# Start of the VectorE program: the scratch instruction that follows the memset of `tz` now takes its input from a PSUM bank

A Trainium2 kernel in raw Bass, reviewed for correctness before it was run.

## The reference

~~~python
import numpy as np
import jax
import jax.numpy as jnp
def _softmax(x, axis=-1):
    return jax.nn.softmax(x, axis=axis)
def _gelu(x):
    return jax.nn.gelu(x, approximate=True)
def _silu(x):
    return jax.nn.silu(x)
def _sigmoid(x):
    return jax.nn.sigmoid(x)
def _layernorm(x, axis=-1, eps=1e-05):
    m = jnp.mean(x, axis=axis, keepdims=True)
    v = jnp.var(x, axis=axis, keepdims=True)
    return (x - m) / jnp.sqrt(v + eps)
def _scatter_add(tgt, idx, src, axis=0):
    return tgt.at[idx].add(src)
def _segment_sum(src, seg, n):
    return jax.ops.segment_sum(src, seg, n)
kernel_name = 'mk_sandwich_d2_jaxref_r8_ad9cd8'
def setup_inputs(seed: int=0):
    np.random.seed(seed)
    _w = jnp.asarray
    def _L0_attn_setup():
        import jax, jax.numpy as jnp
        import numpy as np
        B, S, E, H = (4, 512, 128, 16)
        D = E // H
        def _phi(x):
            return jax.nn.elu(x) + 1.0
        key = jax.random.key(seed)
        k1, k2, k3 = jax.random.split(key, 3)
        x = jax.random.normal(k1, (B, S, E), dtype=jnp.float32)
        W_qkv = jax.random.normal(k2, (E, 3 * E), dtype=jnp.float32) * E ** (-0.5)
        b_qkv = jnp.zeros((3 * E,), dtype=jnp.float32)
        W_proj = jax.random.normal(k3, (E, E), dtype=jnp.float32) * E ** (-0.5)
        b_proj = jnp.zeros((E,), dtype=jnp.float32)
        return {'x': x, 'W_qkv': W_qkv, 'b_qkv': b_qkv, 'W_proj': W_proj, 'b_proj': b_proj}
    _L0_attn_in = _L0_attn_setup()
    def _L0_ffn_setup():
        import jax, jax.numpy as jnp
        import numpy as np
        B, S, D_MODEL, D_FF, E, R, TOP_K = (4, 256, 128, 512, 8, 16, 2)
        key = jax.random.key(seed)
        ks = jax.random.split(key, 9)
        sd = 1.0 / np.sqrt(D_MODEL)
        return {'hidden_states': jax.random.normal(ks[0], (B, S, D_MODEL), jnp.float32), 'wi': jax.random.normal(ks[1], (D_FF, D_MODEL), jnp.float32) * sd, 'bi': jax.random.normal(ks[2], (D_FF,), jnp.float32) * 0.01, 'wo': jax.random.normal(ks[3], (D_MODEL, D_FF), jnp.float32) * (1.0 / np.sqrt(D_FF)), 'bo': jax.random.normal(ks[4], (D_MODEL,), jnp.float32) * 0.01, 'lora_A': jax.random.normal(ks[5], (E, R, D_MODEL), jnp.float32) * sd, 'lora_B': jax.random.normal(ks[6], (E, D_FF, R), jnp.float32) * 0.02, 'gate_w': jax.random.normal(ks[7], (E, D_MODEL), jnp.float32) * sd, 'gate_b': jax.random.normal(ks[8], (E,), jnp.float32) * 0.01}
    _L0_ffn_in = _L0_ffn_setup()
    def _L1_attn_setup():
        import jax, jax.numpy as jnp
        import numpy as np
        B, N, DIM = (2, 256, 128)
        H, DH = (16, 64)
        M = 16
        K = 64
        SCALE = DH ** (-0.5)
        NEG_INF = -jnp.inf
        key = jax.random.key(seed)
        ks = jax.random.split(key, 9)
        s = 0.02
        return {'x': jax.random.normal(ks[0], (B, N, DIM), jnp.float32), 'Wq': jax.random.normal(ks[1], (DIM, H * DH), jnp.float32) * s, 'Wkv': jax.random.normal(ks[2], (DIM, 2 * H * DH), jnp.float32) * s, 'Wo': jax.random.normal(ks[3], (H * DH, DIM), jnp.float32) * s, 'bo': jnp.zeros((DIM,), jnp.float32), 'pre_proj': jax.random.normal(ks[4], (H, H), jnp.float32), 'post_proj': jax.random.normal(ks[5], (H, H), jnp.float32), 'mem_k': jax.random.normal(ks[6], (H, M, DH), jnp.float32), 'mem_v': jax.random.normal(ks[7], (H, M, DH), jnp.float32)}
    _L1_attn_in = _L1_attn_setup()
    def _L1_ffn_setup():
        import jax, jax.numpy as jnp
        import numpy as np
        H = 128
        I = 256
        E = 8
        B, S = (2, 512)
        EPS = 1e-05
        INIT = 0.02
        def _layernorm(x, w, b):
            mu = jnp.mean(x, axis=-1, keepdims=True)
            var = jnp.mean(jnp.square(x - mu), axis=-1, keepdims=True)
            return (x - mu) * jax.lax.rsqrt(var + EPS) * w + b
        key = jax.random.key(seed)
        ks = jax.random.split(key, 9)
        return {'hidden_states': jax.random.normal(ks[0], (B, S, H), jnp.float32), 'ln_w': jnp.ones((H,), jnp.float32), 'ln_b': jnp.zeros((H,), jnp.float32), 'router_w': jax.random.normal(ks[1], (H, E), jnp.float32) * INIT, 'gate_w': jax.random.normal(ks[2], (E, H, I), jnp.float32) * INIT, 'up_w': jax.random.normal(ks[3], (E, H, I), jnp.float32) * INIT, 'down_w': jax.random.normal(ks[4], (E, I, H), jnp.float32) * INIT, 'sh_gate': jax.random.normal(ks[5], (H, I), jnp.float32) * INIT, 'sh_up': jax.random.normal(ks[6], (H, I), jnp.float32) * INIT, 'sh_down': jax.random.normal(ks[7], (I, H), jnp.float32) * INIT}
    _L1_ffn_in = _L1_ffn_setup()
    _d = {'L0_attn_x': _L0_attn_in['x'], 'L0_attn_W_qkv': _L0_attn_in['W_qkv'], 'L0_attn_b_qkv': _L0_attn_in['b_qkv'], 'L0_attn_W_proj': _L0_attn_in['W_proj'], 'L0_attn_b_proj': _L0_attn_in['b_proj'], 'L0_ffn_wi': _L0_ffn_in['wi'], 'L0_ffn_bi': _L0_ffn_in['bi'], 'L0_ffn_wo': _L0_ffn_in['wo'], 'L0_ffn_bo': _L0_ffn_in['bo'], 'L0_ffn_lora_A': _L0_ffn_in['lora_A'], 'L0_ffn_lora_B': _L0_ffn_in['lora_B'], 'L0_ffn_gate_w': _L0_ffn_in['gate_w'], 'L0_ffn_gate_b': _L0_ffn_in['gate_b'], 'L1_attn_Wq': _L1_attn_in['Wq'], 'L1_attn_Wkv': _L1_attn_in['Wkv'], 'L1_attn_Wo': _L1_attn_in['Wo'], 'L1_attn_bo': _L1_attn_in['bo'], 'L1_attn_pre_proj': _L1_attn_in['pre_proj'], 'L1_attn_post_proj': _L1_attn_in['post_proj'], 'L1_attn_mem_k': _L1_attn_in['mem_k'], 'L1_attn_mem_v': _L1_attn_in['mem_v'], 'L1_ffn_ln_w': _L1_ffn_in['ln_w'], 'L1_ffn_ln_b': _L1_ffn_in['ln_b'], 'L1_ffn_router_w': _L1_ffn_in['router_w'], 'L1_ffn_gate_w': _L1_ffn_in['gate_w'], 'L1_ffn_up_w': _L1_ffn_in['up_w'], 'L1_ffn_down_w': _L1_ffn_in['down_w'], 'L1_ffn_sh_gate': _L1_ffn_in['sh_gate'], 'L1_ffn_sh_up': _L1_ffn_in['sh_up'], 'L1_ffn_sh_down': _L1_ffn_in['sh_down']}
    _x0 = _d['L0_attn_x']
    _d['L0_attn_x'] = jax.random.normal(jax.random.fold_in(jax.random.key(seed), 1), (1, 2048, 128), dtype=_x0.dtype)
    del _x0
    return _d
def reference(L0_attn_x, L0_attn_W_qkv, L0_attn_b_qkv, L0_attn_W_proj, L0_attn_b_proj, L0_ffn_wi, L0_ffn_bi, L0_ffn_wo, L0_ffn_bo, L0_ffn_lora_A, L0_ffn_lora_B, L0_ffn_gate_w, L0_ffn_gate_b, L1_attn_Wq, L1_attn_Wkv, L1_attn_Wo, L1_attn_bo, L1_attn_pre_proj, L1_attn_post_proj, L1_attn_mem_k, L1_attn_mem_v, L1_ffn_ln_w, L1_ffn_ln_b, L1_ffn_router_w, L1_ffn_gate_w, L1_ffn_up_w, L1_ffn_down_w, L1_ffn_sh_gate, L1_ffn_sh_up, L1_ffn_sh_down):
    def _L0_attn_ref(x, W_qkv, b_qkv, W_proj, b_proj):
        import jax, jax.numpy as jnp
        import numpy as np
        B, S, E, H = (4, 512, 128, 16)
        D = E // H
        def _phi(x):
            return jax.nn.elu(x) + 1.0
        b, s, _ = x.shape
        qkv = (x @ W_qkv + b_qkv).reshape(b, s, 3, H, D)
        q, k, v = (qkv[:, :, 0], qkv[:, :, 1], qkv[:, :, 2])
        pq, pk = (_phi(q), _phi(k))
        kv = jnp.einsum('bshd,bshm->bhmd', pk, v)
        z = 1.0 / (jnp.einsum('bshd,bhd->bsh', pq, pk.sum(axis=1)) + 1e-06)
        attn = jnp.einsum('bshd,bhmd,bsh->bshm', pq, kv, z)
        attn = attn.reshape(b, s, H * D)
        _proj = attn @ W_proj + b_proj
        return attn
    def _L0_ffn_ref(hidden_states, wi, bi, wo, bo, lora_A, lora_B, gate_w, gate_b):
        import jax, jax.numpy as jnp
        import numpy as np
        B, S, D_MODEL, D_FF, E, R, TOP_K = (4, 256, 128, 512, 8, 16, 2)
        logits = jnp.einsum('bsd,ed->bse', hidden_states, gate_w) + gate_b
        scores = jax.nn.softmax(logits, axis=-1)
        top_v, top_i = jax.lax.top_k(scores, TOP_K)
        val_sum = top_v.sum(axis=-1)
        out = jnp.zeros_like(hidden_states)
        for e in range(E):
            count = (top_i == e).sum(axis=-1).astype(hidden_states.dtype)
            gate = count * val_sum
            inter = jnp.einsum('bsd,fd->bsf', hidden_states, wi) + bi + jnp.einsum('bsr,fr->bsf', jnp.einsum('bsd,rd->bsr', hidden_states, lora_A[e]), lora_B[e])
            h = jax.nn.relu(inter)
            expert_out = jnp.einsum('bsf,df->bsd', h, wo) + bo
            out = out + gate[..., None] * expert_out
        return out
    def _L1_attn_ref(x, Wq, Wkv, Wo, bo, pre_proj, post_proj, mem_k, mem_v):
        import jax, jax.numpy as jnp
        import numpy as np
        B, N, DIM = (2, 256, 128)
        H, DH = (16, 64)
        M = 16
        K = 64
        SCALE = DH ** (-0.5)
        NEG_INF = -jnp.inf
        b, n, _ = x.shape
        q = (x @ Wq).reshape(b, n, H, DH).transpose(0, 2, 1, 3)
        kv = x @ Wkv
        k, v = jnp.split(kv, 2, axis=-1)
        k = k.reshape(b, n, H, DH).transpose(0, 2, 1, 3)
        v = v.reshape(b, n, H, DH).transpose(0, 2, 1, 3)
        k = jnp.concatenate([jnp.broadcast_to(mem_k, (b, H, M, DH)), k], axis=2)
        v = jnp.concatenate([jnp.broadcast_to(mem_v, (b, H, M, DH)), v], axis=2)
        j = n + M
        dots = jnp.einsum('bhid,bhjd->bhij', q, k) * SCALE
        dots = jnp.einsum('bhij,hk->bkij', dots, pre_proj)
        causal = jnp.triu(jnp.ones((n, j), bool), j - n + 1)
        dots = jnp.where(causal, NEG_INF, dots)
        topk_vals = jax.lax.top_k(dots, K)[0]
        thresh = topk_vals[..., -1:]
        dots = jnp.where(dots < thresh, NEG_INF, dots)
        attn = jax.nn.softmax(dots, axis=-1)
        out = jnp.einsum('bhij,bhjd->bhid', attn, v)
        out = out.transpose(0, 2, 1, 3).reshape(b, n, H * DH)
        return out @ Wo + bo
    def _L1_ffn_ref(hidden_states, ln_w, ln_b, router_w, gate_w, up_w, down_w, sh_gate, sh_up, sh_down):
        import jax, jax.numpy as jnp
        import numpy as np
        H = 128
        I = 256
        E = 8
        B, S = (2, 512)
        EPS = 1e-05
        INIT = 0.02
        def _layernorm(x, w, b):
            mu = jnp.mean(x, axis=-1, keepdims=True)
            var = jnp.mean(jnp.square(x - mu), axis=-1, keepdims=True)
            return (x - mu) * jax.lax.rsqrt(var + EPS) * w + b
        b, s, h = hidden_states.shape
        normed = _layernorm(hidden_states, ln_w, ln_b)
        xf = normed.reshape(-1, h)
        logits = xf @ router_w
        top_idx = jnp.argmax(logits, axis=-1)
        top_score = jax.nn.sigmoid(jnp.max(logits, axis=-1))
        def body(acc, ew):
            g, u, d, e = ew
            w = jnp.where(top_idx == e, top_score, 0.0)[:, None]
            xe = xf * w
            hmid = jax.nn.silu(xe @ g) * (xe @ u)
            return (acc + hmid @ d, None)
        routed, _ = jax.lax.scan(body, jnp.zeros_like(xf), (gate_w, up_w, down_w, jnp.arange(E)))
        shared = jax.nn.silu(xf @ sh_gate) * (xf @ sh_up) @ sh_down
        moe_out = (routed + shared).reshape(b, s, h)
        return hidden_states + moe_out
    x = L0_attn_x
    x = x + _layernorm(_L0_attn_ref(_layernorm(x, axis=-1), L0_attn_W_qkv, L0_attn_b_qkv, L0_attn_W_proj, L0_attn_b_proj), axis=-1)
    x = x + _layernorm(_L0_ffn_ref(_layernorm(x, axis=-1), L0_ffn_wi, L0_ffn_bi, L0_ffn_wo, L0_ffn_bo, L0_ffn_lora_A, L0_ffn_lora_B, L0_ffn_gate_w, L0_ffn_gate_b), axis=-1)
    x = x + _layernorm(_L1_attn_ref(_layernorm(x, axis=-1), L1_attn_Wq, L1_attn_Wkv, L1_attn_Wo, L1_attn_bo, L1_attn_pre_proj, L1_attn_post_proj, L1_attn_mem_k, L1_attn_mem_v), axis=-1)
    x = x + _layernorm(_L1_ffn_ref(_layernorm(x, axis=-1), L1_ffn_ln_w, L1_ffn_ln_b, L1_ffn_router_w, L1_ffn_gate_w, L1_ffn_up_w, L1_ffn_down_w, L1_ffn_sh_gate, L1_ffn_sh_up, L1_ffn_sh_down), axis=-1)
    return x
_drawn_inputs = setup_inputs
def setup_inputs(seed=0):
    import zlib
    import numpy as np
    out = dict(_drawn_inputs(seed))
    spreads = {'L0_attn_b_qkv': (0.0, 0.1),
     'L0_attn_b_proj': (0.0, 0.1),
     'L1_attn_bo': (0.0, 0.1),
     'L1_ffn_ln_w': (1.0, 0.6),
     'L1_ffn_ln_b': (0.0, 0.8)}
    factors = {'L0_ffn_bi': 7.699,
     'L0_ffn_bo': 5.639,
     'L0_ffn_gate_b': 26.596,
     'L1_ffn_router_w': 8.0,
     'L1_ffn_gate_w': 8.0,
     'L1_ffn_up_w': 8.0,
     'L1_ffn_down_w': 8.0,
     'L1_ffn_sh_gate': 8.0,
     'L1_ffn_sh_up': 8.0,
     'L1_ffn_sh_down': 8.0}
    for name, (base, spread) in spreads.items():
        noise = np.random.default_rng([zlib.crc32(name.encode()), seed]).standard_normal(out[name].shape)
        drawn = base * np.exp(spread * noise) if base else spread * noise
        out[name] = jnp.asarray(drawn.astype(out[name].dtype))
    for name, factor in factors.items():
        out[name] = (out[name] * factor).astype(out[name].dtype)
    return out
~~~

## The kernel before

This version passed the check below.

Parts that the change does not touch are left out, as marked.

~~~python
from contextlib import ExitStack
import concourse.bass as bass
from concourse import mybir
ALU = mybir.AluOpType
ACT = mybir.ActivationFunctionType
AX = mybir.AxisListType
F32 = mybir.dt.float32
P = 128
TOK = 2048
NT = TOK // P
E0 = 8
FF = 512
H1, DH, MEM, TOPK = 16, 64, 16, 64
INNER = H1 * DH
UNITS = NT * H1
WIDE = MEM + TOK
FI = 256
EPS = 1e-5
LOW = 2.0 ** -30
NS, NA = 5, 4
SC = 1024
BIG_ = 2.0 ** 90
NEAR = 2.0 ** -22
FIRST_FAST = H1
CH = 16
HALF = 2.0 ** 23
CUT = 56
_INS = ['L0_attn_x', 'L0_attn_W_qkv', 'L0_attn_b_qkv', 'L0_ffn_wi', 'L0_ffn_bi', 'L0_ffn_wo', 'L0_ffn_bo',
# ... lines 29 to 100 left out
def build(nc, out, x, Wqkv, bqkv, wi, bi, wo, bo0, loraA, loraB, gate_w, gate_b, Wq, Wkv, Wo, bo1, pre, mem_k, mem_v,
          ln_w, ln_b, router_w, gw1, uw1, dw1, shg, shu, shd):
    fills, ffills = plan_fills(), plan_ffn1()
    with ExitStack() as ctx:
        def sb(name, shape, dt=F32):
            return ctx.enter_context(nc.sbuf_tensor(name, shape, dt))
        def sem(name):
            return ctx.enter_context(nc.semaphore(name))
        Xw = sb("Xw", [P, WIDE])
        X = Xw[:, 0:TOK].rearrange("p (t c) -> p t c", t=NT)
        Y = sb("Y", [P, NT, P])
        hT = sb("hT", [P, TOK])
        BIG = sb("BIG", [P, NT * INNER])
        SA = sb("SA", [P, (NS + NA - 1) * WIDE])
        G = sb("G", [P, H1, P])
        Mk = sb("Mk", [P, H1 * MEM])
        qT = sb("qT", [P, H1, P])
        PT = sb("PT", [P, 4, 512])
# ... lines 119 to 122 left out
        O = sb("O", [P, INNER])
        OT = sb("OT", [P, 8, P])
# ... lines 125 to 141 left out
        rden = sb("rden", [P, 2, H1])
        tz = SA[:, 12000:12512]
        tb = sb("tb", [P, 16], mybir.dt.bfloat16)
        s_tz = ctx.enter_context(nc.semaphore("s_tz"))
        ident = sb("ident", [P, P])
# ... lines 147 to 173 left out
        V = BIG[:, :].rearrange("p (t c) -> p t c", t=NT)
# ... lines 175 to 192 left out
        S = [SA[:, n * WIDE:(n + 1) * WIDE] for n in range(NS)]
        A = [SA[:, (NS + n) * WIDE:(NS + n + 1) * WIDE] for n in range(NA - 1)] + [Xw[:, :]]
# ... lines 195 to 203 left out
        XS = BIG[:, 6144:8192].rearrange("p (t c) -> p t c", t=NT)
        WkS = BIG[:, 4096:4096 + 8192].rearrange("p (r c k n) -> p r c k n", r=2, c=8, k=4)
        banks = [ctx.enter_context(nc.psum_tensor(f"bank{n}", [P, 2, 512] if n < 4 and n % 2 == 0 else [P, 512], F32))
                 for n in (0, 2, 4, 5, 6, 7)]
        bank = [banks[0][:, 0, :], banks[0][:, 1, :], banks[1][:, 0, :], banks[1][:, 1, :],
                banks[2][:, :], banks[3][:, :], banks[4][:, :], banks[5][:, :]]
        score = [banks[0][:, :, :].rearrange("p a b -> p (a b)"), banks[1][:, :, :].rearrange("p a b -> p (a b)")]
# ... lines 211 to 345 left out
        def _(act):
            acts = [0]
            def link(ins):
                acts[0] += 1
                ins.then_inc(s_act, 1)
                act.wait_ge(s_act, acts[0])
            def drain(name, dst, func=ACT.Copy, src=lambda b: b, **kw):
                n = fills.index(name)
                act.wait_ge(s_fill, n + 1)
                act.activation(dst, src(bank[n % 8]), func, **kw).then_inc(s_drain_a, 1)
            def sqrt(n):
                act.wait_ge(s_var, n)
# ... lines 358 to 387 left out
            act.wait_ge(s_fill, n + 1)
            act.activation(lAT, bank[n % 8][:, 0:P], ACT.Copy)
            act.activation(gwT[:, :], bank[n % 8][:, P:P + E0], ACT.Copy).then_inc(s_drain_a, 1)
            sqrt(3)
            for b in range(4):
# ... lines 393 to 430 left out
            def turned(first, count):
                for n in range(first, first + count):
                    kind, v, c = pieces[n]
                    act.wait_ge(s_tfill, n + 1)
                    src = bank[4 + n % 2]
                    if kind == "p":
                        w = min(512, P * (v // H1 + 1) - 512 * c)
# ... lines 438 to 477 left out
            def fdrain(name, dst, func=ACT.Copy, **kw):
                n = ffills.index(name)
                act.wait_ge(s_ffill, n + 1)
                act.activation(dst, bank[n % 8], func, **kw).then_inc(s_fdrain_a, 1)
            sqrt(6)
            sqrt(7)
# ... lines 484 to 500 left out
        def _(pe):
            def open_fill(name):
                n = fills.index(name)
                if n >= 8:
                    m = n - 8
                    pe.wait_ge(s_drain_a if fills.engine[m] == "act" else s_drain_v, fills.drained(m))
                return bank[n % 8]
            def turn_rows(which, count, src):
                pe.wait_ge(s_rows, count)
# ... lines 510 to 606 left out
            k = open_fill("memscore")
            pe.wait_ge(s_mkS, 1)
            for c in range(8):
                last = pe.matmul(k[:, 0:H1 * MEM], WqT[:, c, :], mkS[:, c].rearrange("p k m -> p (k m)"),
                                 start=(c == 0), stop=(c == 7))
            last.then_inc(s_fill, 1)
            for g in range(4):
                k = open_fill(("G", g))
                pe.wait_ge(s_WkS, g + 1)
                for c in range(8):
                    last = pe.matmul(k, WqT[:, c, :], WkS[:, g % 2, c].rearrange("p k n -> p (k n)"),
                                     start=(c == 0), stop=(c == 7))
                last.then_inc(s_fill, 1)
            turn_rows(("h", 2), 3, Y)
            pe.wait_ge(s_drain_a, fills.drained(fills.index(("h", 2, 3))))
            for t in range(NT):
                for b in range(2):
                    k = open_fill(("v", t, b))
                    pe.matmul(k, hT[:, P * t:P * t + P], Wv_sb[:, 512 * b:512 * b + 512], start=True, stop=True)\
                        .then_inc(s_fill, 1)
            pe.wait_ge(s_drain_a, fills.engine.count("act"))
            pe.wait_ge(s_drain_v, fills.engine.count("dve"))
            pe.wait_ge(s_mv, 16 * H1)
            def scores(u):
                t, h = divmod(u, H1)
                if h == 0:
                    if u:
                        pe.wait_ge(s_sdrain, sbase[u])
                    for g in range(2):
                        for i in range(8):
                            last = pe.matmul(score[g][:, P * i:P * i + P], G[:, 8 * g + i, :], hT[:, P * t:P * t + P],
                                             start=True, stop=True)
                        last.then_inc(s_qfill, 1)
                    pe.wait_ge(s_qT, 2 * t + 2)
                n = wide(t)
                for c in range(-(-n // 512)):
                    slot = sbase[u] + c // 2
                    if c % 2 == 0 and slot - 2 >= sbase[u - h]:
                        pe.wait_ge(s_sdrain, slot - 1)
                    a, b = 512 * c, min(512 * c + 512, n)
                    to = score[slot % 2][:, a - SC * (c // 2):b - SC * (c // 2)]
                    d0 = max(a, n - P)
                    masked = d0 < b
                    if c == 0:
                        pe.matmul(to[:, 0:MEM], hT[:, P * t:P * t + P], Mk[:, MEM * h:MEM * h + MEM], start=True, stop=False,
                                  skip_group_check=True)
                        last = pe.matmul(to[:, MEM:], qT[:, h, :], hT[:, 0:b - MEM], start=False, stop=not masked,
                                         skip_group_check=True)
                    else:
                        last = pe.matmul(to, qT[:, h, :], hT[:, a - MEM:b - MEM], start=True, stop=not masked,
                                         skip_group_check=True)
                    if masked:
                        last = pe.matmul(to[:, d0 - a:b - a], ident[:, :], cmask[:, d0 - (n - P):b - (n - P)], start=False,
                                         stop=True, skip_group_check=True)
                    if c % 2 or b == n:
                        last.then_inc(s_sfill, 1)
            def values(u):
                t, h = divmod(u, H1)
                pe.wait_ge(s_prob, u + 1)
                acc_bank = bank[6 + h // 8]
                if h % 8 == 0 and t:
                    pe.wait_ge(s_O, 2 * t - 1 + h // 8)
                n0 = tbase[u]
                np_ = -(-(t + 1) // 4)
                def turn(c):
                    n = n0 + c
                    if n >= 2:
                        pe.wait_ge(s_tdrain, n - 1)
                    blocks = min(4, t + 1 - 4 * c)
                    for i in range(blocks):
                        j = 4 * c + i
                        last = pe.transpose(bank[4 + n % 2][:, P * i:P * i + P],
                                            A[u % NA][:, MEM + P * j:MEM + P * j + P], ident[:, :])
                    last.then_inc(s_tfill, 1)
                def product(c):
                    n = n0 + c
                    pe.wait_ge(s_tdrain, n + 1)
                    blocks = min(4, t + 1 - 4 * c)
                    for i in range(blocks):
                        j = 4 * c + i
                        last = pe.matmul(acc_bank[:, DH * (h % 8):DH * (h % 8) + DH], PT[:, pcount[n] % 4, P * i:P * i + P],
                                         V[:, j, DH * h:DH * h + DH], start=(j == 0 and h % 8 == 0), stop=False,
                                         skip_group_check=True)
                    last.then_inc(s_pv, 1)
                turn(0)
                for c in range(np_):
                    if c + 1 < np_:
                        turn(c + 1)
                    product(c)
                if h % 8 == 7:
                    g = h // 8
                    n = tbase["m", u // 8]
                    pe.wait_ge(s_tdrain, n - 1)
                    pe.wait_ge(s_pm, u + 1)
                    pe.transpose(bank[4 + n % 2][:, 0:P], Pm[:, 8 * g:8 * g + 8, :].rearrange("p h m -> p (h m)"),
                                 ident[:, :]).then_inc(s_tfill, 1)
                    pe.wait_ge(s_tdrain, n + 1)
                    pe.matmul(acc_bank, PmT[:, g, :], mvd[:, g, :], start=False, stop=True, skip_group_check=True)\
                        .then_inc(s_half, 1)
                for v in ([t - 1] if h == 3 and t else []) + ([t] if u == UNITS - 1 else []):
                    n = tbase["o", v]
                    pe.wait_ge(s_O, 2 * v + 2)
                    for g in range(2):
                        pe.wait_ge(s_tdrain, n + g - 1)
                        for i in range(4):
                            last = pe.transpose(bank[4 + (n + g) % 2][:, P * i:P * i + P],
                                                O[:, P * (4 * g + i):P * (4 * g + i) + P], ident[:, :])
                        last.then_inc(s_tfill, 1)
                    pe.wait_ge(s_tdrain, n + 2)
                    y = bank[4 + (n + 2) % 2][:, 0:P]
                    for i in range(8):
                        pe.matmul(y, OT[:, i, :], Wo_sb[:, i, :], start=(i == 0), stop=False)
                    pe.matmul(y, onerow[:, :], rows[:, 392:520], start=False, stop=True).then_inc(s_tfill, 1)
            for s in range(-2, UNITS + 3):
                if s + 2 < UNITS:
                    scores(s + 2)
                if 0 <= s - 3 < UNITS:
                    values(s - 3)
            def open_ffill(name):
                n = ffills.index(name)
                if n >= 8:
                    m = n - 8
                    pe.wait_ge(s_fdrain_a if ffills.engine[m] == "act" else s_fdrain_v, ffills.drained(m))
                return bank[n % 8]
            pe.wait_ge(s_tdrain, len(pieces))
            pe.wait_ge(s_rows, 4)
            for b in range(4):
                k = open_ffill(("xf", b))
                for i in range(4):
                    last = pe.transpose(k[:, P * i:P * i + P], N1[:, 4 * b + i, :], ident[:, :])
                last.then_inc(s_ffill, 1)
            pe.wait_ge(s_fdrain_a, 4)
            pe.wait_ge(s_ln, 48)
            k = open_ffill("logit1")
            for t in range(NT):
                last = pe.matmul(k[:, E0 * t:E0 * t + E0], hT[:, P * t:P * t + P], rw_sb[:, :], start=True, stop=True)
            last.then_inc(s_ffill, 1)
            pe.wait_ge(s_rows, 5)
            for b in range(4):
                k = open_ffill(("xs", b))
                for i in range(4):
                    last = pe.transpose(k[:, P * i:P * i + P], XS[:, 4 * b + i, :], ident[:, :])
                last.then_inc(s_ffill, 1)
            pe.wait_ge(s_fdrain_a, 8)
            pe.wait_ge(s_wf, 16 * 6)
            def up(n):
                e, b = divmod(n, 4)
                src = (xsT if e < E0 else hT[:, :])[:, 512 * b:512 * b + 512]
                for i in range(2):
                    for kind, w in (("g", gw_sb), ("u", uw_sb)):
                        k = open_ffill((kind, e, b, i))
                        pe.matmul(k, w[:, e, P * i:P * i + P], src, start=True, stop=True).then_inc(s_ffill, 1)
            def down(n):
                e, b = divmod(n, 4)
                pe.wait_ge(s_fdrain_v, ffills.drained(ffills.index(("u", e, b, 1))))
                k = open_ffill(("d", e, b))
                for i in range(4):
                    for c in range(2):
                        last = pe.matmul(k[:, P * i:P * i + P], hm[:, n % 4, c, P * i:P * i + P], dw_sb[:, e, c, :],
                                         start=(c == 0), stop=(c == 1))
                last.then_inc(s_ffill, 1)
            up(0)
            for n in range(4 * (E0 + 1)):
                if n + 1 < 4 * (E0 + 1):
                    up(n + 1)
                down(n)
        @block.vector
        def _(dve):
            done = [0]
            def mark(ins):
                done[0] += 1
                ins.then_inc(s_dve, 1)
            def link(ins):
                mark(ins)
                dve.wait_ge(s_dve, done[0])
            norms = [0]
            def normalize(src, dst):
                norms[0] += 1
                for t in range(NT):
                    mark(dve.bn_stats(st6[:, t, :], src[:, t, :]))
                dve.wait_ge(s_dve, done[0])
                for t in range(NT):
                    mark(dve.bn_aggr(mv[:, t, :], st6[:, t, :]))
                dve.wait_ge(s_dve, done[0])
                dve.tensor_scalar(mv[:, :, 1], mv[:, :, 1], EPS, None, ALU.add).then_inc(s_var, 1)
                dve.wait_ge(s_std, norms[0])
                link(dve.reciprocal(rstd[:, :], std[:, :]))
                for t in range(NT):
                    mark(dve.tensor_scalar(dst[:, t, :], src[:, t, :], mv[:, t, 0:1], rstd[:, t:t + 1],
                                           ALU.subtract, ALU.mult))
                dve.wait_ge(s_dve, done[0])
            def drained(name):
                n = fills.index(name)
                dve.wait_ge(s_fill, n + 1)
                return bank[n % 8]
            def bc(ap, n):
                return ap.unsqueeze(len(ap.shape)).to_broadcast(list(ap.shape) + [n])
            T1r = T1.rearrange("p (t c) -> p t c", t=NT)
            dve.memset(tz[:, :], 0.25).then_inc(s_tz, 1)
            dve.wait_ge(s_tz, 1)
            link(dve.tensor_scalar(tb[:, 0:16], tz[:, 0:16], tz[:, 0:1], -2.0, ALU.is_lt, ALU.mult))
            dve.wait_ge(s_x, 16)
            normalize(X, Y)
            dve.sem_inc(s_rows, 1)
            for b in range(4):
                k = drained(("q", b))
                dve.tensor_scalar(pqT[:, 512 * b:512 * b + 512], k, bcol[:, 0:1], None, ALU.add).then_inc(s_drain_v, 1)
            keys = kvr[:, :, 0:P]
            dve.wait_ge(s_drain_a, fills.drained(fills.index(("kv", 7))))
            dve.tensor_scalar(T1r, keys, 0.0, None, ALU.min).then_inc(s_phi_in, 1)
            dve.wait_ge(s_drain_v, 4)
            dve.tensor_scalar(T2, pqT, 0.0, None, ALU.min).then_inc(s_phi_in, 1)
            dve.wait_ge(s_phi, 1)
            dve.scalar_tensor_tensor(out=keys, in0=keys, scalar=0.0, in1=T1r, op0=ALU.max, op1=ALU.add).then_inc(s_pk, 1)
            dve.wait_ge(s_phi, 2)
            dve.scalar_tensor_tensor(out=pqT, in0=pqT, scalar=0.0, in1=T2, op0=ALU.max, op1=ALU.add).then_inc(s_pq, 1)
            k = drained("kvsum")
            dve.wait_ge(s_const, 3 + 2 * E0 + 3)
            mark(dve.tensor_tensor(kvm[:, 0:P], k[:, 0:P], bdm[:, :], ALU.mult))
            dve.tensor_copy(ksum, k[:, P:P + 1]).then_inc(s_drain_v, 1)
            dve.wait_ge(s_drain_v, 5)
            dve.wait_ge(s_dve, done[0])
            dve.tensor_scalar(kvm[:, P:P + 16], bdm[:, :].rearrange("p (b m) -> p b m", b=16)[:, :, 0], ksum, None,
                              ALU.mult).then_inc(s_kvm, 1)
            for b in range(8):
                k = drained(("att", b)).rearrange("p (t c) -> p t c", t=2)
                d = sm[:, 0:4, :].rearrange("p a t -> p (a t)")[:, 0:32].rearrange("p (t h) -> p t h", t=2)
                link(dve.tensor_scalar(d, k[:, :, P:P + 16], 1e-6, None, ALU.add))
                link(dve.reciprocal(d, d))
                dve.tensor_tensor(Y[:, 2 * b:2 * b + 2, :].rearrange("p t (h m) -> p t h m", h=16),
                                  k[:, :, 0:P].rearrange("p t (h m) -> p t h m", h=16), bc(d, 8), ALU.mult)\
                    .then_inc(s_drain_v, 1)
                dve.wait_ge(s_drain_v, 6 + b)
            normalize(Y, T1r)
            link(dve.tensor_tensor(X[:, :, :], X[:, :, :], T1r, ALU.add))
            normalize(X, Y)
            dve.sem_inc(s_rows, 1)
            k = drained("logit0")
            L, oh1, oh2, tmp = rt[:, 0], rt[:, 1], rt[:, 2], rt[:, 3]
            dve.tensor_copy(L.rearrange("p t e -> p (t e)"), k[:, 0:NT * E0]).then_inc(s_drain_v, 1)
            dve.wait_ge(s_drain_v, fills.drained(fills.index("logit0")))
            link(dve.tensor_reduce(sm[:, 0, :], L, AX.X, ALU.max))
            dve.tensor_tensor(L, L, bc(sm[:, 0, :], E0), ALU.subtract).then_inc(s_logit, 1)
            dve.wait_ge(s_exp, 1)
            link(dve.tensor_reduce(sm[:, 1, :], L, AX.X, ALU.add))
            dve.wait_ge(s_const, 3 + 2 * E0 + 3)
            def first_max(values, best, onehot):
                link(dve.tensor_reduce(best, values, AX.X, ALU.max))
                link(dve.tensor_tensor(tmp, values, bc(best, E0), ALU.is_equal))
                link(dve.tensor_tensor(tmp, tmp, rank8[:, :, :], ALU.mult))
                link(dve.tensor_reduce(sm[:, 7, :], tmp, AX.X, ALU.max))
                link(dve.tensor_tensor(onehot, tmp, bc(sm[:, 7, :], E0), ALU.is_equal))
            first_max(L, sm[:, 2, :], oh1)
            link(dve.scalar_tensor_tensor(out=L, in0=oh1, scalar=-2.0, in1=L, op0=ALU.mult, op1=ALU.add))
            first_max(L, sm[:, 3, :], oh2)
            link(dve.tensor_tensor(sm[:, 2, :], sm[:, 2, :], sm[:, 3, :], ALU.add))
            link(dve.reciprocal(sm[:, 1, :], sm[:, 1, :]))
            link(dve.tensor_tensor(sm[:, 2, :], sm[:, 2, :], sm[:, 1, :], ALU.mult))
            for n in range(2):
                for b in range(4):
                    k = drained(("lowrank", b)).rearrange("p (t e r) -> p t e r", t=4, e=E0)
                    ins = dve.tensor_tensor(pick[:, n, 4 * b:4 * b + 4, :].rearrange("p t (e r) -> p t e r", e=E0), k,
                                            bc((oh1, oh2)[n][:, 4 * b:4 * b + 4, :], MEM), ALU.mult)
                    if n == 1:
                        ins.then_inc(s_drain_v, 1)
                    else:
                        mark(ins)
                dve.wait_ge(s_dve, done[0])
                if n:
                    dve.wait_ge(s_drain_v, fills.drained(fills.index(("lowrank", 3))))
                dve.sem_inc(s_pick, 1)
            for b in range(4):
                k = drained(("ffn0", b))
                for i in range(4):
                    t = 4 * b + i
                    ins = dve.tensor_scalar(Y[:, t, :], k[:, P * i:P * i + P], sm[:, 2, t:t + 1], None, ALU.mult)
                    if i < 3:
                        mark(ins)
                ins.then_inc(s_drain_v, 1)
                if b == 1:
                    dve.wait_ge(s_wa, 16 * 7)
                    link(dve.tensor_scalar(pre_b, pre_b, DH ** -0.5 * LOW, None, ALU.mult))
            dve.wait_ge(s_dve, done[0])
            dve.wait_ge(s_drain_v, fills.drained(fills.index(("ffn0", 3))))
            dve.wait_ge(s_drain_a, fills.drained(fills.index("memk")))
            dve.tensor_tensor(mkS, mkT.unsqueeze(2).to_broadcast([P, 8, H1, MEM]), bc(pre_b, MEM), ALU.mult)\
                .then_inc(s_mkS, 1)
            for g in range(4):
                if g >= 2:
                    dve.wait_ge(s_fill, fills.index(("G", g - 2)) + 1)
                for c in range(8):
                    ins = dve.tensor_tensor(WkS[:, g % 2, c], WkT[:, c, :].unsqueeze(1).to_broadcast([P, 4, P]),
                                            bc(pre_b[:, c, 4 * g:4 * g + 4], P), ALU.mult)
                    if c < 7:
                        mark(ins)
                ins.then_inc(s_WkS, 1)
            dve.wait_ge(s_WkS, 4)
            dve.wait_ge(s_mkS, 1)
            normalize(Y, T1r)
            link(dve.tensor_tensor(X[:, :, :], X[:, :, :], T1r, ALU.add))
            normalize(X, Y)
            dve.sem_inc(s_rows, 1)
            def direct(u):
                t = u // H1
                n = wide(t)
                s_, a_, m_ = S[u % NS][:, 0:n], A[u % NA][:, 0:n], m8[:, u % 2]
                dve.wait_ge(s_sdrain, sbase[u + 1])
                link(dve.max(m_[:, 0, :], s_))
                if u == NA - 1:
                    dve.wait_ge(s_put, 16)
                if u >= NA:
                    dve.wait_ge(s_tfill, tbase[u - NA] + -(-((u - NA) // H1 + 1) // 4))
                    dve.wait_ge(s_pm, u - NA + 1)
                if u >= 4:
                    dve.wait_ge(s_prob, u - 3)
                mark(dve.tensor_scalar(negm[:, u % 4:u % 4 + 1], m_[:, 0, 0:1], -1.0 / LOW, None, ALU.mult))
                link(dve.match_replace(a_, m_[:, 0, :], s_, -2.0))
                for r in range(1, 8):
                    link(dve.max(m_[:, r, :], a_))
                    if r < 7:
                        link(dve.match_replace(a_, m_[:, r, :], a_, -2.0))
                dve.tensor_scalar(a_, s_, m_[:, 7, 7:8], 2.0, ALU.is_lt, ALU.mult).then_inc(s_keep, 1)
            def normalized(half):
                t, g = divmod(half, 2)
                dve.wait_ge(s_half, half + 1)
                if g == 0 and t:
                    dve.wait_ge(s_tfill, tbase["o", t - 1] + 2)
                link(dve.reciprocal(rden[:, t % 2, 8 * g:8 * g + 8], den[:, t % 2, 8 * g:8 * g + 8]))
                dve.tensor_tensor(O[:, 512 * g:512 * g + 512].rearrange("p (h d) -> p h d", h=8),
                                  bank[6 + g].rearrange("p (h d) -> p h d", h=8),
                                  bc(rden[:, t % 2, 8 * g:8 * g + 8], DH), ALU.mult).then_inc(s_O, 1)
            def chunk(u, c):
                t = u // H1
                if c == 0:
                    dve.wait_ge(s_sdrain, sbase[u + 1])
                ins = dve.max(cand[:, u % 2, c, :], S[u % NS][:, c:wide(t):CH])
                if c == CH - 1:
                    mark(ins)
                    chunks_done[u] = done[0]
            def below(u):
                t, h = divmod(u, H1)
                n = wide(t)
                dve.wait_ge(s_cnt, u - FIRST_FAST + 1)
                mark(dve.tensor_scalar(cutt[:, u % 2:u % 2 + 1], cnt[:, t % 2, h:h + 1], -0.5, TOPK - n / 2 + 0.25,
                                       ALU.mult, ALU.add))
                at = done[0]
                dve.wait_ge(s_below, u - FIRST_FAST + 1)
                mark(dve.max(r8[:, t % 2, h, :], A[u % NA][:, 0:n]))
                dve.wait_ge(s_dve, at)
                mark(dve.tensor_scalar(idx[:, t % 2, h:h + 1], cutt[:, u % 2:u % 2 + 1], HALF, -HALF, ALU.add, ALU.add))
                below_done[u] = done[0]
            def pick_threshold(u):
                t, h = divmod(u, H1)
                dve.wait_ge(s_dve, below_done[u])
                mark(dve.scalar_tensor_tensor(out=one8[:, :], in0=place[:, :], scalar=idx[:, t % 2, h:h + 1],
                                              in1=r8[:, t % 2, h, :], op0=ALU.is_equal, op1=ALU.mult,
                                              accum_out=thr[:, u % 2:u % 2 + 1]))
                mark(dve.scalar_tensor_tensor(out=tie[:, :], in0=r8[:, t % 2, h, 1:2], scalar=-BIG_,
                                              in1=cutb[:, t % 2, h:h + 1], op0=ALU.mult, op1=ALU.is_le))
                thr_done[u] = done[0]
            def scale_threshold(u):
                dve.wait_ge(s_dve, thr_done[u])
                if u >= FIRST_FAST + 4:
                    dve.wait_ge(s_lose, u - FIRST_FAST - 3)
                dve.tensor_scalar(thrb[:, u % 4:u % 4 + 1], thr[:, u % 2:u % 2 + 1], BIG_, None, ALU.mult)\
                    .then_inc(s_keep, 1)
            def doubt_rows(u):
                dve.wait_ge(s_dve, thr_done[u])
                for g in range(4):
                    rows_g = slice(32 * g, 32 * g + 32)
                    mark(dve.scalar_tensor_tensor(out=doubt[:, g:g + 1], in0=thr[rows_g, u % 2:u % 2 + 1], scalar=0.0,
                                                  in1=tie[rows_g, :], op0=ALU.is_equal, op1=ALU.max))
                thr_done[u] = done[0]
            def doubt_max(u):
                dve.wait_ge(s_dve, thr_done[u])
                mark(dve.tensor_reduce(doubts[:, 0, 0:1], doubt[:, :], AX.X, ALU.max))
                thr_done[u] = done[0]
            def doubt_turn(u):
                dve.wait_ge(s_dve, thr_done[u])
                mark(dve.transpose(doubts[:, 1, :], doubts[:, 0, :]))
                thr_done[u] = done[0]
            def doubt_any(u):
                dve.wait_ge(s_dve, thr_done[u])
                mark(dve.tensor_reduce(flag[:, :], doubts[0:1, 1, :], AX.X, ALU.max))
                thr_done[u] = done[0]
            def settle(u):
                t, h = divmod(u, H1)
                n = wide(t)
                s_, a_, m_ = S[u % NS][:, 0:n], A[u % NA][:, 0:n], r8[:, t % 2, h, :]
                dve.wait_ge(s_dve, thr_done[u])
                doubtful = dve.value_load(flag[0:1, 0:1], min_val=0, max_val=1)
                with dve.If(doubtful != 0):
                    for r in range(8):
                        dve.max(m_, a_ if r else s_)
                        dve.drain()
                        if r < 7:
                            dve.match_replace(a_, m_, a_ if r else s_, -2.0)
                            dve.drain()
                    dve.tensor_copy(thr[:, u % 2:u % 2 + 1], m_[:, 7:8])
                    dve.drain()
            steps = (doubt_rows, doubt_max, doubt_turn, doubt_any, settle)
            def fast(u):
# ... lines 1009 to 1012 left out
                for r in range(CUT // 8):
                    mark(dve.max(m_[:, r, :], c_))
                    at = done[0]
                    if more:
                        chunk(u + 1, 2 * r)
                    if r == 0:
                        dve.wait_ge(s_dve, at)
                        if u >= 4:
                            dve.wait_ge(s_prob, u - 3)
                        mark(dve.tensor_scalar(negm[:, u % 4:u % 4 + 1], m_[:, 0, 0:1], -1.0 / LOW, None, ALU.mult))
                        if u - 2 >= FIRST_FAST:
                            pick_threshold(u - 2)
# ... lines 1025 to 1038 left out
                v = m_[:, CUT // 8 - 1, 7:8]
                mark(dve.tensor_scalar(cutt[:, u % 2:u % 2 + 1], v, -BIG_ * (1 - NEAR), None, ALU.mult))
                at = done[0]
                if more:
                    chunk(u + 1, 13)
                dve.wait_ge(s_dve, at)
                dve.scalar_tensor_tensor(out=cutb[:, t % 2, h:h + 1], in0=v, scalar=-BIG_ * (1 + NEAR),
                                         in1=cutt[:, u % 2:u % 2 + 1], op0=ALU.mult, op1=ALU.max).then_inc(s_cut, 1)
                if more:
                    chunk(u + 1, 14)
                    chunk(u + 1, 15)
            chunks_done, below_done, thr_done = {}, {}, {}
            link(dve.memset(doubts[:, :, :], 0.0))
            for s in range(UNITS + 5):
                if s < FIRST_FAST:
# ... lines 1054 to 1071 left out
            dve.wait_ge(s_got, 16)
            link(dve.tensor_tensor(X[:, :, :], X[:, :, :], N1, ALU.add))
            normalize(X, Y)
            normalize(Y, N1)
            dve.wait_ge(s_ln, 48)
            link(dve.tensor_tensor(N1, N1, lnw[:, 0, :].unsqueeze(1).to_broadcast([P, NT, P]), ALU.mult))
            dve.tensor_tensor(N1, N1, lnw[:, 1, :].unsqueeze(1).to_broadcast([P, NT, P]), ALU.add).then_inc(s_rows, 1)
            n = ffills.index("logit1")
            dve.wait_ge(s_ffill, n + 1)
            dve.tensor_copy(L.rearrange("p t e -> p (t e)"), bank[n % 8][:, 0:NT * E0]).then_inc(s_fdrain_v, 1)
            dve.wait_ge(s_fdrain_v, 1)
            first_max(L, sm[:, 4, :], oh1)
            dve.sem_inc(s_sig_in, 1)
            dve.wait_ge(s_sig, 1)
            dve.tensor_tensor(XS, N1, bc(sm[:, 5, :], P), ALU.mult).then_inc(s_rows, 1)
            def ff(name):
                n = ffills.index(name)
                dve.wait_ge(s_ffill, n + 1)
                return bank[n % 8]
            def hidden(n):
                e, b = divmod(n, 4)
                if n >= 4:
                    dve.wait_ge(s_ffill, ffills.index(("d", *divmod(n - 4, 4))) + 1)
                for i in range(2):
                    dve.wait_ge(s_fdrain_a, ffills.drained(ffills.index(("g", e, b, i))))
                    dve.tensor_tensor(hm[:, n % 4, i, :], sg[:, (2 * n + i) % 4, :], ff(("u", e, b, i)), ALU.mult)\
                        .then_inc(s_fdrain_v, 1)
            def gather(n):
# ... lines 1100 to 1107 left out
                for i in range(4):
                    t = 4 * b + i
                    ins = dve.scalar_tensor_tensor(out=Y[:, t, :], in0=k[:, P * i:P * i + P], scalar=oh1[:, t, e:e + 1],
                                                   in1=Y[:, t, :], op0=ALU.mult, op1=ALU.add)
                    if i < 3:
                        mark(ins)
# ... lines 1114 to 1123 left out
def kernel(**inputs):
# ... lines 1125 to 1129 left out
    for name in _INS:
        a = np.ascontiguousarray(inputs[name])
        arrays[f"in_{name}"] = a
        args.append(nc.dram_tensor(f"in_{name}", a.shape, mybir.dt.from_np(a.dtype), kind="ExternalInput").ap())
    out = nc.dram_tensor("out", (1, TOK, P), F32, kind="ExternalOutput").ap()
# ... lines 1135 to 1137 left out
~~~

## The change

Before the kernel proper begins, VectorE issues one stand-alone scratch instruction. It used to compare the SBUF scratch `tz` with a per-partition scalar and write bf16 into `tb`. It now takes a top-8 maximum straight from 128 columns of PSUM bank 0 into eight columns of `tz`, exercising `max` with a PSUM source. Nothing downstream uses the result, and the rest of the four-layer computation is unchanged.

~~~diff
--- before.py
+++ after.py
@@ -803,9 +803,9 @@
                 return ap.unsqueeze(len(ap.shape)).to_broadcast(list(ap.shape) + [n])
             T1r = T1.rearrange("p (t c) -> p t c", t=NT)
             dve.memset(tz[:, :], 0.25).then_inc(s_tz, 1)
             dve.wait_ge(s_tz, 1)
-            link(dve.tensor_scalar(tb[:, 0:16], tz[:, 0:16], tz[:, 0:1], -2.0, ALU.is_lt, ALU.mult))
+            link(dve.max(tz[:, 256:264], bank[0][:, 0:128]))
             dve.wait_ge(s_x, 16)
             normalize(X, Y)
             dve.sem_inc(s_rows, 1)
             for b in range(4):
~~~

## The check

The check is the build for the chip, then a run in the instruction-level simulator with its race detector on. The run must end, and the outputs must be finite and agree with the reference within bounds. The ways it can end:

A. it passes
B. a data race: two accesses to the same memory (SBUF, PSUM or DRAM) that nothing orders, a PSUM bank conflict among them
C. a semaphore race: a wait that different increments can meet, or an increment or clear that is not ordered with a wait and can change what the wait sees
D. deadlock or hang: instructions wait on each other for ever, whether the build finds the cycle, the simulator stops, or the run times out
E. NaN or inf turns up in an output or on the way
F. wrong values: finite, but they differ from the reference by more than the check allows
G. a read of memory that was never written or still holds another tile's data, or an access out of bounds
H. the build refuses the kernel: no space, an operand or instruction that the hardware rules do not allow, or a check of the builder such as low-precision accumulation
I. the chip stops the program with an error

## The review, before the run

The change is one VectorE instruction: `link(dve.max(tz[:, 256:264], bank[0][:, 0:128]))`.

**Source, bank 0.** It must be written before this read. Only TensorE, ScalarE and VectorE can write PSUM. VectorE's earlier work in this block is `dve.memset(tz[:, :], 0.25)`, which writes SBUF. The only wait before the read is `dve.wait_ge(s_tz, 1)`, met by that same memset. There is no wait on `s_fill`, `s_x` or any TensorE semaphore.

Everywhere else VectorE reads a bank only after a fill wait, as in `drained`: `dve.wait_ge(s_fill, n + 1)`. The new line bypasses this.

**When it runs.** It follows one 512-column memset, ahead of `dve.wait_ge(s_x, 16)`, so the input `x` need not have landed. The visible row transposes of `fills` go through `turn_rows`, which waits on `s_rows`. VectorE raises that only after `normalize(X, Y)`, later in its own program. If fill 0 is the first row transpose, bank 0 cannot have been written when `max` executes. If fill 0 is a weight transpose gated only by a DMA, it is still unordered with this read and very likely later. No visible line initialises the bank.

**What the read returns.** The simulator holds NaN in never-written memory, so all 128 × 128 elements are NaN. On the chip PSUM keeps whatever the previous kernel left (the Trainium skill, "PSUM — Partial Sum Buffer"). The old line read only `tz`, just memset, so it was safe.

**Race on bank 0.** If the first fill waits for `s_rows`, the chain is closed: `link` waits for the `max` to complete, then VectorE normalizes and runs `dve.sem_inc(s_rows, 1)`, then TensorE writes. If the first fill is a weight transpose, there is a genuine read/write race. The fill plan is not shown. The bad read would normally come first in time.

**Destination.** `tz` is `SA[:, 12000:12512]`, so the output is SA columns 12256–12263. `A[0]` starts at 5 × 2064 = 10320, so these are its columns 1936–1943. `wide(t)` passes 1936 only at t = 15 (16 + 128 × 16 = 2064). The slot is produced before it is consumed there, so a stray NaN should be overwritten. Early SA aliases are hidden, but the memset already wrote the same columns in the passing version. The memset and `max` are ordered by `s_tz`.

**Semaphores.** One `link` replaces one `link`, so `done[0]` and every later `s_dve` value are unchanged. `s_tz` has one increment and one wait. No new deadlock or semaphore race appears.

**Operand rules.** The output is eight fp32 columns, the input 128 fp32 columns in one bank, with one PSUM input and both operands starting at partition 0. VectorE may read PSUM. A refusal by the builder is unlikely.

**Lost write.** `tb` is now never written, and no visible code reads it.

**Numerics.** The eight values feed nothing visible, so wrong final values are unlikely. A pass needs the simulator to let the NaN operand through.

Least trust: the operand `bank[0][:, 0:128]`, read before any producer. The remaining doubt is whether it is reported as an unwritten read or as a NaN on the way.

A 10%, B 6%, C 1%, D 1%, E 15%, F 1%, G 62%, H 3%, I 1%.

Forecast: G

## The result

The version read memory that it had not written, or went out of bounds.

~~~text
RuntimeError: Attempt to read data for psum tensor bank0 (id: 1) accessed memory that's uninitialized
~~~

## The repair

A later version passed the same check. Against the failing version:

~~~diff
--- before.py
+++ after.py
@@ -798,19 +798,19 @@
             def drained(name):
                 n = fills.index(name)
                 dve.wait_ge(s_fill, n + 1)
                 return bank[n % 8]
             def bc(ap, n):
                 return ap.unsqueeze(len(ap.shape)).to_broadcast(list(ap.shape) + [n])
             T1r = T1.rearrange("p (t c) -> p t c", t=NT)
             dve.memset(tz[:, :], 0.25).then_inc(s_tz, 1)
             dve.wait_ge(s_tz, 1)
-            link(dve.max(tz[:, 256:264], bank[0][:, 0:128]))
+            link(dve.max(tb[:, 0:8], tz[:, 0:128]))
             dve.wait_ge(s_x, 16)
             normalize(X, Y)
             dve.sem_inc(s_rows, 1)
             for b in range(4):
                 k = drained(("q", b))
                 dve.tensor_scalar(pqT[:, 512 * b:512 * b + 512], k, bcol[:, 0:1], None, ALU.add).then_inc(s_drain_v, 1)
             keys = kvr[:, :, 0:P]
             dve.wait_ge(s_drain_a, fills.drained(fills.index(("kv", 7))))
             dve.tensor_scalar(T1r, keys, 0.0, None, ALU.min).then_inc(s_phi_in, 1)
~~~

## Why

The fault is the source operand of one line: `link(dve.max(tz[:, 256:264], bank[0][:, 0:128]))`.

`bank[0]` is `banks[0][:, 0, :]`, the first half of the PSUM tensor created with the name `f"bank{n}"` for n = 0. That is the `bank0` of the message.

The order of events in the VectorE block is short:

1. `dve.memset(tz[:, :], 0.25).then_inc(s_tz, 1)` writes SBUF columns 12000 to 12511 of `SA`.
2. `dve.wait_ge(s_tz, 1)` is met by that memset.
3. The `max` reads 128 columns of `bank[0]` on all partitions.

Nothing before step 3 in this block writes PSUM, and the wait in step 2 says nothing about another engine. The other VectorE reads of a fill whose wait is printed go through `drained` or `ff`, or wait on `s_ffill` directly, so they first wait until TensorE has filled the bank. This line has no such wait.

It also stands before `dve.wait_ge(s_x, 16)` and before the first `dve.sem_inc(s_rows, 1)`, the signal that VectorE gives after `normalize(X, Y)`. When the simulator executed the `max`, bytes of `bank0` had no writer yet. It refused the read with "accessed memory that's uninitialized".

The message names the tensor but not the instruction. The link to this line rests on three facts. It is the only line that changed. The version before it passed. The version that replaces it passes.

The repair is `link(dve.max(tb[:, 0:8], tz[:, 0:128]))`. The second operand is what removes the fault: `tz[:, 0:128]` lies inside the 512 columns that the memset has written, and `s_tz` orders the two. For this read that is a cure, because the instruction now has a defined input. It does not make an early read of PSUM legal; it gives that read up.

The first operand changed too, from `tz[:, 256:264]` to `tb[:, 0:8]`. That has no part in the message, which concerns a read of PSUM. The old destination was fully inside `tz`, was ordered after the memset, and is an output. The new one puts the result in the bf16 scratch `tb`, which no line printed above reads. The semaphore count is the same in all three versions: one `link`, so one increment of `s_dve`.

Three things stay open. The line that first fills bank 0 is left out, so it is not known which TensorE instruction that is or what it waits for. Whether a race on the bank would also have been reported is therefore not settled. A version that keeps a PSUM source but places the `max` after a fill wait, and before that bank's drain is counted, was not run.

## On a chip

Nothing shown suggests that a chip would refuse this read: the Trainium skill, "PSUM — Partial Sum Buffer", says that a fresh process reads 0.0 and that later kernels find what the previous one left. The eight results land in scratch columns where the passing versions left 0.25, and no printed line is seen to use them before they are overwritten, though some early views of `SA` may be left out, so wrong output is not to be expected from the stale value alone. If the first fill of bank 0 does not wait for VectorE, which the left-out lines decide, the same page says that the two accesses could collide and raise an error.

## The review in hindsight

The forecast was right. The deciding step was to ask for the writer of `bank[0]` and to find that the only wait ahead of the read is `dve.wait_ge(s_tz, 1)`, "met by that same memset". The contrast with `drained`, which waits on `s_fill`, confirmed it.

The doubt between G and E came from treating never-written memory as NaN that might flow on. The run shows the read itself was refused, so no NaN was reported. The review was careful to leave open which instruction first fills the bank, and the run does not settle that either.

## What to carry to other kernels

When an instruction at the head of an engine's program gets a new source operand, name the instruction that writes that source and the wait that orders the two. A scratch result that nobody uses does not excuse a VectorE read like this one: the simulator checks its source operand, not the use of the result. A wait that was enough for the old operand may say nothing about a buffer that another engine fills, as `s_tz`, enough for `tz`, says nothing about `bank[0]` here.
